# A change to a kernel

A Trainium2 kernel in raw Bass. Each change is traced through the code before it is run; then its result is given, and at the end why.

## The inputs

From the reference program:

~~~python
kernel_name = 'mk_seq_postln_d2_jaxref_r8_7576e4'
~~~

The reference program's inputs, by name, type and shape:

~~~text
L0_attn_x: float32 [2, 1024, 128]
L0_attn_W_K: float32 [16, 64, 128]
L0_attn_W_Q: float32 [16, 64, 128]
L0_attn_W_V: float32 [16, 64, 128]
L0_attn_W_O: float32 [128, 1024]
L0_ffn_W_r: float32 [128, 128]
L0_ffn_W_k: float32 [128, 128]
L0_ffn_W_v: float32 [128, 128]
L0_ffn_mu_r: float32 [128]
L0_ffn_mu_k: float32 [128]
L1_attn_bv_q: float32 [16, 8]
L1_attn_bv_k: float32 [16, 8]
L1_attn_bv_v: float32 [16, 8]
L1_ffn_Wr: float32 [128, 8]
L1_ffn_br: float32 [8]
L1_ffn_W1: float32 [8, 128, 128]
L1_ffn_b1: float32 [8, 128]
L1_ffn_W2: float32 [8, 128, 128]
L1_ffn_b2: float32 [8, 128]
~~~

## The kernel

This version passes the check below. Parts that the changes do not touch are left out, as marked.

~~~python
from contextlib import ExitStack
import concourse.bass as bass
from concourse import mybir
ALU = mybir.AluOpType
ACT = mybir.ActivationFunctionType
AX = mybir.AxisListType
F32 = mybir.dt.float32
F32R = mybir.dt.float32r
BF16 = mybir.dt.bfloat16
P = 128
B = 2
T = 1024
NB = T // P
HALF = 512
# ... lines 15 to 34 stand in the diff
        def sem(name):
# ... lines 36 to 50 stand in the diff
        e = [[sb(f"e{h}{n}", [P, T]) for n in range(RING)] for h in range(2)]
# ... lines 52 to 78 stand in the diff
        rec_ready = sem("rec_ready")
        v_scaled_ready = sem("v_scaled_ready")
# ... lines 81 to 395 stand in the diff
EPS = 1e-5
def norm_buffers(sb, sem, name):
    return {"stats": [sb(f"{name}_stats{n}", [P, GB, 6]) for n in range(2)],
            "moments": [sb(f"{name}_moments{n}", [P, GB, 2]) for n in range(2)],
            "std": [sb(f"{name}_std{n}", [P, GB]) for n in range(2)],
            "stats_ready": sem(f"{name}_stats_ready"), "variance_ready": sem(f"{name}_variance_ready"),
            "std_ready": sem(f"{name}_std_ready"), "inverse_ready": sem(f"{name}_inverse_ready")}
def norm_statistics(nc, dve, norm, g, y):
    stats, moments = norm["stats"][g % 2], norm["moments"][g % 2]
    for j in range(GB):
# ... lines 406 to 409 left out
def norm_root(nc, act, norm, g, eps):
    act.wait_ge(norm["variance_ready"], (g + 1) * GB)
    nc.scalar.activation(norm["std"][g % 2][:, :], norm["moments"][g % 2][:, :, 1], ACT.Sqrt,
                         bias=eps).then_inc(norm["std_ready"], 1)
def norm_apply(nc, dve, norm, g, y, out, ready):
# ... lines 415 to 418 left out
    for j in range(GB):
        last = nc.vector.tensor_scalar(out[:, j, :], y[:, j, :], moments[:, j, 0:1], std[:, j:j + 1],
                                       ALU.subtract, ALU.mult)
# ... lines 422 to 424 left out
QUAD = 4
QUADS = B * H1 // QUAD
PARTS = 3
STACK = 96
BLOCK_STEPS = [[0], [1], [2], [3], [4, 5], [6, 7]]
KEY_PIECES = {0: [(0, 0, 512), (512, 512, 512)], 1: [(128, 128, 384), (512, 512, 512)],
              2: [(256, 256, 256), (512, 512, 512)], 3: [(384, 384, 128), (512, 512, 512)],
              4: [(512, 512, 512)], 5: [(128, 640, 384)], 6: [(0, 768, 256)], 7: [(256, 896, 128)]}
SPAN = [(0, 1024), (128, 1024), (256, 1024), (384, 1024), (128, 1024), (0, 384)]
# ... lines 434 to 445 left out
def mix_and_sigmoid_attention(nc, psum, x_rows, wo, w_o_loaded, w_rkv, columns, sign_v, z_t, q_parts, k_parts, y3, acc_read, x3_ready, norm3, experts, last_part):
    with ExitStack() as ctx:
        def sb(name, shape, dt=F32):
            return ctx.enter_context(nc.sbuf_tensor("m_" + name, shape, dt))
        def sem(name):
            return ctx.enter_context(nc.semaphore("m_" + name))
        bank_a = [psum[:, g * HALF:(g + 1) * HALF] for g in range(GROUPS)]
        bank_b = [psum[:, (GROUPS + g) * HALF:(GROUPS + g + 1) * HALF] for g in range(GROUPS)]
        tiles = [psum[:, 2 * n * HALF:2 * (n + 1) * HALF] for n in range(SLOTS)]
# ... lines 455 to 460 left out
        def in_work(width=HALF):
# ... lines 462 to 482 left out
        k_stack = [sb(f"k{n}", [STACK, QUAD, T], BF16) for n in range(2)]
        values = [sb(f"v{n}", [P, NB, QUAD, 32]) for n in range(2)]
        x_loaded = sem("x_loaded")
# ... lines 486 to 497 left out
        v_psum = sem("v_psum")
# ... lines 499 to 503 left out
        high_ready = sem("high_ready")
# ... lines 505 to 508 left out
        parts_stored = [sem(f"parts_stored{b}") for b in range(B)]
# ... lines 510 to 518 left out
        stacked = [sem(f"stacked{n}") for n in range(2)]
        values_ready = sem("values_ready")
        scores_ready = sem("scores_ready")
# ... lines 522 to 528 left out
        ident, from_key_on = experts["consts"][:, P:2 * P], experts["consts"][:, 2 * P:3 * P]
# ... lines 530 to 533 left out
        def first(s):
            return isinstance(s, int) and s == 0
        def rows(g):
# ... lines 537 to 547 left out
        def _(sp):
            sp.dma_start(x1[:, :, :], x_rows).then_inc(x_loaded, 16)
            sp.dma_start(cols[:, 0:4], columns).then_inc(small_loaded, 16)
            sp.dma_start(sv[:, :], sign_v.partition_broadcast(P)).then_inc(small_loaded, 16)
            sp.dma_start(experts["consts"][:, :], experts["consts_dram"]).then_inc(small_loaded, 16)
# ... lines 553 to 561 left out
            def load(s, par):
                for r, q_src, k_src in stack_loads(s):
                    sp.dma_start(q_stack[par][r, :, :], q_src).then_inc(stacked[par], 16)
                    sp.dma_start(k_stack[par][r, :, :], k_src).then_inc(stacked[par], 16)
# ... lines 566 to 580 left out
            def body(s, par):
                sp.wait_ge(scores_ready, (s - 1) * NT)
                load(s, par)
# ... lines 584 to 588 left out
        def _(pool):
# ... lines 590 to 603 left out
        def _(pe):
            def project(g, half):
                for j in range(half * GB // 2, (half + 1) * GB // 2):
                    n = g * GB + j
                    for pair in range(PAIRS):
                        step = n // NB * PAIRS + pair
                        m = pe.matmul(bank_a[g][:, j * P:(j + 1) * P],
                                      z_t[:, step * T + n % NB * P:step * T + (n % NB + 1) * P], wo[:, pair, :],
                                      start=(pair == 0), stop=(pair == PAIRS - 1))
                if half == 1:
                    m.then_inc(out_ready, 1)
# ... lines 615 to 664 left out
            def scores(s, par, at):
                k, j = at // QUAD, at % QUAD
                tile = tiles[at % SLOTS]
                if not (first(s) and at < SLOTS):
                    pe.wait_ge(attn_ready, s * NT + (at - SLOTS + 1))
                for i in BLOCK_STEPS[k]:
                    keys = k_stack[par][:, j, i * P:(i + 1) * P]
                    for col, q0, width in KEY_PIECES[i]:
                        m = pe.matmul(tile[:, col:col + width], keys, q_stack[par][:, j, q0:q0 + width], start=True, stop=True)
                m.then_inc(scores_ready, 1)
            def weigh(s, par, k, piece):
                if k == 0 and piece == 0:
                    pe.wait_ge(values_ready, s + 1)
                if k == 0 and first(s):
                    pe.wait_ge(parts_ready, GROUPS)
                elif k == 0:
                    pe.wait_ge(acc_read[piece], s)
                if piece == 0:
                    pe.wait_ge(masked_ready, s * NT + (k + 1) * QUAD)
                i, (col, q0, width) = [(i, cut) for i in BLOCK_STEPS[k] for cut in KEY_PIECES[i]][piece]
                for j in range(QUAD):
                    m = pe.matmul(acc[32 * j:32 * j + 32, q0:q0 + width], values[par][:, i, j, :],
                                  a[j][k % RING1][:, col:col + width], start=(i == 0), stop=True,
                                  skip_group_check=True)
                if piece == 1:
                    m.then_inc(steps_done, 1)
            def body(s, par):
                if first(s):
                    pe.wait_ge(first_queries, LOADS // 2)
                    pe.wait_ge(first_keys, LOADS // 2)
                else:
                    pe.wait_ge(stacked[par], s * (LOADS // 2) + (LOADS // 2 if par else 0))
                for at in range(NT):
                    scores(s, par, at)
                    for back, k, piece in pieces_at(at):
                        if not (back and first(s)):
                            weigh(s - back, (par + back) % 2, k, piece)
# ... lines 702 to 713 left out
        def _(act):
            def transposed1(g):
                act.wait_ge(x1t_psum, g + 1)
                b, t0 = g // 2, g % 2 * HALF
# ... lines 718 to 721 left out
                for n, c in ((0, OMR), (1, OMK)):
                    nc.scalar.activation(mixed[n][g % 2], x1t[:, b, t0:t0 + HALF], ACT.Identity,
                                         scale=cols[:, c:c + 1]).then_inc(prev_ready, 1)
# ... lines 725 to 759 left out
            def body(s):
                for k in range(NS):
                    for j in range(QUAD):
                        at = k * QUAD + j
                        act.wait_ge(scores_ready, s * NT + (at + 1))
                        if not (first(s) and k < RING1) and j == 0:
                            act.wait_ge(steps_done, s * NS + (k - RING1 + 1))
                        c0, c1 = SPAN[k]
                        nc.scalar.activation(a[j][k % RING1][:, c0:c1], tiles[at % SLOTS][:, c0:c1], ACT.Sigmoid,
                                             scale=4.0 * DH1 ** -0.5).then_inc(attn_ready, 1)
# ... lines 770 to 949 left out
    def sb(name, shape, dt=F32):
        return ctx.enter_context(nc.sbuf_tensor("e_" + name, shape, dt))
    x = {"consts": sb("consts", [P, 3 * P + E1]), "consts_dram": consts,
         "w_router": sb("wr", [P, 32]), "b_router": sb("br", [P, E1]),
         "w1": z_t[:, 14 * T:15 * T], "w2": z_t[:, 15 * T:16 * T].rearrange("p (e d) -> p e d", e=E1), "b1": sb("b1", [P, E1]),
         "b2": sb("b2", [PAD, GB * P]),
         "w1_hi": sb("w1_hi", [P, E1 * P], F32R), "w1_lo": sb("w1_lo", [P, E1 * P], F32R)}
# ... lines 957 to 960 left out
def mixture_of_experts(nc, ctx, psum, experts, z_t, y3, acc_read, x3_ready, norm3, out):
    N = B * NB
    def sb(name, shape, dt=F32):
        return ctx.enter_context(nc.sbuf_tensor("e_" + name, shape, dt))
    def sem(name):
        return ctx.enter_context(nc.semaphore("e_" + name))
    bank = [psum[:, n * HALF:(n + 1) * HALF] for n in range(8)]
# ... lines 968 to 978 left out
    def two(name, shape, dt=F32):
        return [sb(f"{name}{n}", shape, dt) for n in range(2)]
    consts_f = experts["consts"]
    ident = consts_f[:, P:2 * P]
# ... lines 983 to 987 left out
    free = iter(range(0, QUAD * RING1 * T, HALF))
    def in_z_t(width=HALF):
# ... lines 990 to 1002 left out
    earlier = two("earlier", [P, E1], BF16)
# ... lines 1004 to 1018 left out
    exp_ready = sem("exp_ready")
# ... lines 1020 to 1051 left out
    def tensor_program(pe):
# ... lines 1053 to 1070 left out
        def places(g):
# ... lines 1072 to 1074 left out
            for back in range(1, GB):
                m = pe.matmul(at[:, back:GB, :], ones[:, :], chosen[g][:, 0:GB - back, :], start=False, stop=True,
                              skip_group_check=True)
            if g >= 1:
                pe.wait_ge(earlier_ready, g)
                m = pe.matmul(at, ones[:, :], earlier[g % 2][:, :].unsqueeze(1).broadcast_to([P, GB, E1]), start=False, stop=True,
                              skip_group_check=True)
# ... lines 1082 to 1090 left out
        def bias(g):
# ... lines 1092 to 1147 left out
    def scalar_program(act):
# ... lines 1149 to 1153 left out
        def exponentials(g):
            act.wait_ge(shifted_ready, g + 1)
            nc.scalar.activation(ex[g % 2][:, :, :], ex[g % 2][:, :, :], ACT.Exp).then_inc(exp_ready, 1)
# ... lines 1157 to 1161 left out
        def turned_weight(g):
# ... lines 1163 to 1165 left out
            nc.scalar.activation(weight_t[g % 2][:, :], weight_bank[g % 2], ACT.Copy).then_inc(weight_t_ready, 1)
        def copied_logits(g):
# ... lines 1168 to 1170 left out
            nc.scalar.activation(logits_t[g % 2][:, :], small_bank[g % 2][:, 0:P], ACT.Copy).then_inc(logits_t_ready, 1)
# ... lines 1172 to 1182 left out
        for step in range(GROUPS * E1):
# ... lines 1184 to 1187 left out
            nc.scalar.activation(hid[step % 2][:, :], hidden_bank[step % 2], ACT.Relu,
                                 bias=b1s[:, x:x + 1]).then_inc(hid_ready, 1)
# ... lines 1190 to 1203 left out
    def vector_program(dve):
        def wide(x):
# ... lines 1206 to 1212 left out
        def choose(g):
            p = g % 2
            dve.wait_ge(logits_psum, g + 1)
            nc.vector.tensor_tensor(logits[p][:, :, :], logits_bank[g % 2],
                                    br[:, :].unsqueeze(1).broadcast_to([P, GB, E1]), ALU.add).then_inc(routed[g], 1)
            dve.wait_ge(routed[g], 1)
            nc.vector.tensor_reduce(top[p][:, :], logits[p][:, :, :], AX.X, ALU.max).then_inc(routed[g], 1)
            dve.wait_ge(routed[g], 2)
            nc.vector.tensor_tensor(ex[p][:, :, :], logits[p][:, :, :], wide(top[p]), ALU.subtract).then_inc(shifted_ready, 1)
            nc.vector.tensor_tensor(tied[p][:, :, :], logits[p][:, :, :], wide(top[p]), ALU.is_equal).then_inc(routed[g], 1)
            dve.wait_ge(routed[g], 3)
            nc.vector.tensor_tensor(tied[p][:, :, :], tied[p][:, :, :],
                                    consts_f[:, 3 * P:3 * P + E1].unsqueeze(1).broadcast_to([P, GB, E1]), ALU.mult).then_inc(routed[g], 1)
            dve.wait_ge(routed[g], 4)
            nc.vector.tensor_reduce(top[p][:, :], tied[p][:, :, :], AX.X, ALU.max).then_inc(routed[g], 1)
            dve.wait_ge(routed[g], 5)
            nc.vector.tensor_tensor(chosen[g][:, :, :], tied[p][:, :, :], wide(top[p]), ALU.is_equal).then_inc(chosen_ready, 1)
        def scale(g):
            p = g % 2
            dve.wait_ge(exp_ready, g + 1)
            nc.vector.tensor_reduce(gate[p][:, :], ex[p][:, :, :], AX.X, ALU.add).then_inc(routed[g], 1)
# ... lines 1234 to 1238 left out
            nc.vector.tensor_tensor(gx[p][:, :, :], x3[:, rows(g), :], gate[p][:, :].unsqueeze(2).broadcast_to([P, GB, P]),
                                    ALU.mult).then_inc(gx_ready, 1)
        def accumulate(g):
# ... lines 1242 to 1245 left out
            nc.vector.tensor_reduce(group_sum[:, :], chosen[g][:, :, :].rearrange("p j e -> p e j"), AX.X,
                                    ALU.add).then_inc(group_summed, 1)
# ... lines 1248 to 1250 left out
            else:
                nc.vector.tensor_tensor(after[:, :], earlier[g % 2][:, :], group_sum[:, :], ALU.add).then_inc(earlier_ready, 1)
        def weigh(g):
            p = g % 2
            dve.wait_ge(places_psum, g + 1)
            nc.vector.tensor_scalar(placed[p][:, :, :], places_bank[g % 2], float(CAPACITY), None,
                                    ALU.is_lt).then_inc(routed[g], 1)
            dve.wait_ge(routed[g], 8)
            nc.vector.tensor_tensor(placed[p][:, :, :], placed[p][:, :, :], chosen[g][:, :, :], ALU.mult).then_inc(routed[g], 1)
            dve.wait_ge(routed[g], 9)
            nc.vector.tensor_tensor(weight[g][:, 0:GB * E1].rearrange("p (j e) -> p j e", j=GB), placed[p][:, :, :],
                                    wide(gate[p]), ALU.mult).then_inc(weight_ready, 1)
        def low_part(g):
            dve.wait_ge(gxt_high, g + 1)
            nc.vector.tensor_tensor(gxt_lo[g % 2][:, :], turned_bank[g % 2], gxt_hi[g % 2][:, :].bitcast(F32),
                                    ALU.subtract).then_inc(gxt_ready, 1)
        def begin(g):
            dve.wait_ge(bias_psum, g + 1)
            nc.vector.tensor_tensor(y[:, rows(g), :], blocks(turned_bank[g % 2]), x3[:, rows(g), :], ALU.add).then_inc(y_ready, 1)
# ... lines 1270 to 1302 left out
        for step in range(GROUPS * E1):
# ... lines 1304 to 1309 left out
            if x == 3 and g + 1 < GROUPS:
                weigh(g + 1)
# ... lines 1312 to 1317 left out
            for n, at in ((2, 2), (3, 9)):
                if step == at + 3:
                    choose(n)
                if step == at + 4:
                    scale(n)
                    if n + 1 < GROUPS:
                        accumulate(n)
        statistics4(GROUPS - 1)
        apply4(GROUPS - 1)
    return {"sync": sync_program, "gpsimd": gpsimd_program, "tensor": tensor_program, "scalar": scalar_program,
            "vector": vector_program}
def build(nc, a, out):
    q_parts = nc.dram_tensor("q_parts", (PARTS, P, B * T), BF16, kind="Internal").ap()
    k_parts = nc.dram_tensor("k_parts", (PARTS, P, B * T), BF16, kind="Internal").ap()
# ... lines 1332 to 1341 stand in the diff
        acc_read = [ctx.enter_context(nc.semaphore(f"acc_read{n}")) for n in range(2)]
        norm3 = norm_buffers(lambda name, shape: ctx.enter_context(nc.sbuf_tensor(name, shape, F32)),
                             lambda name: ctx.enter_context(nc.semaphore(name)), "norm3")
        last_part = mixture_of_experts(nc, ctx, psum, experts, z_t, y3, acc_read, x3_ready, norm3, out)
        mix_and_sigmoid_attention(nc, psum, a["x_rows"], wo, w_o_loaded, a["w_rkv"], a["columns"], a["sign_v"], z_t,
                                  q_parts, k_parts, y3, acc_read, x3_ready, norm3, experts, last_part)
def kernel(**inputs):
    import numpy as np
    import concourse.bacc as bacc
    from concourse.bass_utils import run_bass_kernel_spmd
    x = {name: np.asarray(value) for name, value in inputs.items()}
    def rows(y):
        return y.reshape(-1, P, y.shape[-1]).transpose(1, 0, 2)
    heads = np.stack([x["L0_attn_W_K"], x["L0_attn_W_Q"], x["L0_attn_W_V"]])
    e1 = x["L1_ffn_W1"].shape[0]
    arrays = {
        "x_t": x["L0_attn_x"].transpose(0, 2, 1).reshape(B * P, T),
        "x_rows": rows(x["L0_attn_x"]),
        "w_kq": heads[0:2].reshape(2, PAIRS, P, P).transpose(1, 3, 0, 2).reshape(PAIRS * P, 2 * P),
        "w_v": heads[2].reshape(PAIRS // 2, 2 * P, P).transpose(0, 2, 1).reshape(PAIRS // 2 * P, 2 * P),
        "w_o": x["L0_attn_W_O"].reshape(P, PAIRS, P).transpose(2, 1, 0),
        "w_rkv": np.stack([x["L0_ffn_W_r"].T, x["L0_ffn_W_k"].T, x["L0_ffn_W_v"].T], axis=1),
        "columns": np.stack([x["L0_ffn_mu_r"], x["L0_ffn_mu_k"], x["L1_attn_bv_q"].reshape(-1),
# ... lines 1365 to 1369 left out
        "b1": x["L1_ffn_b1"].T,
        "w2": x["L1_ffn_W2"].transpose(1, 0, 2),
        "b2": x["L1_ffn_b2"],
        "consts": np.concatenate([np.tril(np.ones((P, P))), np.eye(P), np.triu(np.ones((P, P))),
# ... lines 1374 to 1383 left out
~~~

## The check

Each version is built for the chip and then run in the instruction-level simulator with its race detector on. The run must end, and the outputs must be finite and agree with the reference within bounds. A version can fail by a data race, a semaphore race, a deadlock, NaN or inf, wrong values, a read of memory that it has not written, or a refusal by the build. The simulator fills memory that was never written with NaN and refuses most reads of bytes that still belong to an earlier tile.

## Change 1, to the kernel above

~~~diff
--- before.py
+++ after.py
@@ -15,20 +15,38 @@
 PAIRS = 8
 DH0 = 64
 STEPS = B * PAIRS
-TILES = [[(0, 7)], [(1, 7)], [(0, 6)], "k", "q", [(1, 6)], [(0, 5)], [(1, 5)], [(1, 4)], "v", [(1, 3), (1, 2)], [(0, 4)], [(0, 3), (0, 2)], [(0, 1), (0, 0)], [(1, 1), (1, 0)]]
 SLOTS = 3
-SCALE_AT = {2: [(1, 1), (1, 0), (0, 7)], 6: [(0, 6)], 8: [(0, 5)], 12: [(0, 4)], 13: [(0, 3), (0, 2)]}
-WEIGH_AT = {1: [(1, 3)], 2: [(1, 2)], 4: [(1, 1), (1, 0)], 6: [(0, 7)], 8: [(0, 6)], 12: [(0, 5)], 13: [(0, 4)]}
-COPY_AT = 4
-def left_over(table):
-    return [i for k in sorted(table) for back, i in table[k] if back]
-UNITS = [unit for tile in TILES if tile not in ("k", "q", "v") for unit in tile]
-UNIT_AT = {unit: n for n, unit in enumerate(UNITS)}
+RING = 5
+LARGEST = 3e38
+TILES = [(7,), "k", (6,), "q", (5,), (3,), (4,), "v", (2,), (1, 0)]
+INVERT_AT = {2: [(0, 7)], 5: [(0, 6)], 6: [(0, 5), (0, 3)], 9: [(0, 4)], 0: [(1, 2)], 1: [(1, 1), (1, 0)]}
+WEIGH_AT = {3: [(0, 7)], 5: [(0, 6)], 7: [(0, 5), (0, 3)], 9: [(0, 4)], 1: [(1, 2), (1, 1), (1, 0)]}
+COPY_AT = 2
+BLOCKS_AT = [i for what in TILES if what not in ("k", "q", "v") for i in what]
+PLACE = {i: n for n, i in enumerate(BLOCKS_AT)}
 PIECES = {7: [(0, 0, 512), (512, 512, 512)], 6: [(0, 0, 512), (512, 512, 384)],
-          5: [(128, 0, 384), (512, 384, 384)], 4: [(256, 0, 256), (512, 256, 384)],
-          3: [(0, 0, 512)], 2: [(512, 0, 384)], 1: [(0, 0, 256)], 0: [(512, 0, 256)]}
-RING = 4
-def softmax_attention(nc, psum, x_t, w_kq, w_v, consts, z_t, k_hi, w_o, w_o_loaded):
+          5: [(128, 0, 384), (512, 384, 384)], 4: [(256, 0, 256), (512, 256, 384)]}
+def has(s, what):
+    return what not in ("k", "q", "v") or s <= (STEPS - 3 if what == "v" else STEPS - 2)
+def slots_of():
+    at, users, free = {}, {}, 0
+    before = {}
+    fills = [(-1, "k"), (-1, "q"), (-2, "v"), (-1, "v")]
+    fills += [(s, what) for s in range(STEPS) for what in TILES if has(s, what)]
+    for fill in fills:
+        wide = 2 if isinstance(fill[1], tuple) and fill[1][0] >= 4 else 1
+        at[fill] = [(free + n) % SLOTS for n in range(wide)]
+        before[fill] = [(users[slot], n) for n, slot in enumerate(at[fill]) if slot in users]
+        for n, slot in enumerate(at[fill]):
+            users[slot] = (fill, n)
+        free += wide
+    return at, before
+SLOT_AT, USED_BEFORE = slots_of()
+def number(s, i, h):
+    return (s * NB + PLACE[i]) * 2 + h
+def place(s, i):
+    return s * NB + PLACE[i]
+def softmax_attention(nc, psum, x_t, w_kq, w_v, tril, z_t, wo, w_o, w_o_loaded):
     with ExitStack() as ctx:
         def sb(name, shape, dt=F32):
             return ctx.enter_context(nc.sbuf_tensor("a0_" + name, shape, dt))
@@ -36,15 +54,14 @@
             return ctx.enter_context(nc.semaphore("a0_" + name))
         tiles = [psum[:, 2 * n * HALF:2 * (n + 1) * HALF] for n in range(SLOTS)]
         z_acc = psum[:, 2 * SLOTS * HALF:]
+        x_raw = [z_t[:, (14 + b) * T:(15 + b) * T] for b in range(B)]
+        w_raw = z_t[:, 12 * T:12 * T + PAIRS * 2 * P]
+        wv_raw = z_t[:, 11 * T:12 * T]
+        tril_raw = z_t[:, 10 * T:10 * T + P]
         x_hi, x_lo = sb("x_hi", [P, B * T], F32R), sb("x_lo", [P, B * T], F32R)
-        w_raw = sb("w", [P, 2 * P])
-        w_hi, w_lo = sb("w_hi", [P, 2 * P], F32R), sb("w_lo", [P, 2 * P], F32R)
-        wv_raw = sb("wv", [P, 2 * P])
-        wv_hi, wv_lo = sb("wv_hi", [P, 2 * P], F32R), sb("wv_lo", [P, 2 * P], F32R)
-        xv_hi, xv_lo = sb("xv_hi", [P, HALF], F32R), sb("xv_lo", [P, HALF], F32R)
-        k_lo, q_hi, q_lo = (sb(n, [P, T], F32R) for n in ("k_lo", "q_hi", "q_lo"))
-        k_stack, qh_stack, ql_stack = ([[sb(f"{s}{n}{h}", [P, T], F32R) for h in range(2)] for n in range(2)]
-                                       for s in ("ks", "qh", "ql"))
+        w_hi, w_lo = sb("w_hi", [P, PAIRS * 2 * P], F32R), sb("w_lo", [P, PAIRS * 2 * P], F32R)
+        wv_hi, wv_lo = sb("wv_hi", [P, T], F32R), sb("wv_lo", [P, T], F32R)
+        k_hi, k_lo, q_hi, q_lo = ([sb(f"{name}{n}", [P, T], F32R) for n in range(2)] for name in ("kh", "kl", "qh", "ql"))
         V_SET = NB * 2 * P
         v_all = sb("v", [P, 2 * V_SET])
         v_scaled = [sb(f"vs{n}", [P, 2, DH0]) for n in range(RING)]
@@ -52,27 +69,22 @@
         row_min = sb("min", [P, 2, NB])
         row_sum = sb("sum", [P, 2, NB])
         row_rec = sb("rec", [P, NB, 2])
-        consts_f = e[0][2][:, 0:2 * P]
-        ident = sb("ident", [P, P], BF16)
-        above = sb("above", [P, P], BF16)
-        consts_loaded = sem("consts_loaded")
-        consts_ready = sem("consts_ready")
+        masks = sb("masks", [P, T], BF16)
+        x_loaded = [sem(f"x_loaded{b}") for b in range(B)]
         w_loaded = sem("w_loaded")
+        w_rest_loaded = sem("w_rest_loaded")
         wv_loaded = sem("wv_loaded")
-        xv_loaded = sem("xv_loaded")
-        x_loaded = [sem(f"x_loaded{b}") for b in range(B)]
+        tril_loaded = sem("tril_loaded")
+        masks_ready = sem("masks_ready")
         x_high_ready = sem("x_high_ready")
         x_low_ready = sem("x_low_ready")
         w_high_ready = sem("w_high_ready")
         w_low_ready = sem("w_low_ready")
-        wv_high_ready = sem("wv_high_ready")
-        wv_low_ready = sem("wv_low_ready")
         kq_psum = sem("kq_psum")
         v_psum = sem("v_psum")
         high_ready = sem("high_ready")
         low_ready = sem("low_ready")
         v_ready = sem("v_ready")
-        stacked = [sem(f"stacked{h}") for h in range(2)]
         scores_ready = sem("scores_ready")
         min_ready = sem("min_ready")
         exp_ready = sem("exp_ready")
@@ -81,315 +93,247 @@
         z_steps = sem("z_steps")
         z_copied = sem("z_copied")
         def ring_free(eng, s, i):
-            if not (isinstance(s, int) and 8 * s + 7 - i < RING):
-                eng.wait_ge(z_steps, s * 8 + (8 - i - RING))
-        def has(s, what):
-            return not isinstance(s, int) or s <= (STEPS - 3 if what == "v" else STEPS - 2)
+            if place(s, i) >= RING:
+                eng.wait_ge(z_steps, place(s, i) - RING + 1)
+        def tile_of(s, what, n=0):
+            return tiles[SLOT_AT[s, what][n]]
+        def scored(s, what, i, h):
+            w = (i + 1) * P
+            if i >= 4:
+                return tile_of(s, what, h)[:, PIECES[i][0][0]:PIECES[i][0][0] + w]
+            col = h * HALF + sum((j + 1) * P for j in what[:what.index(i)])
+            return tile_of(s, what)[:, col:col + w]
         block = ctx.enter_context(nc.Block())
         @block.sync
         def _(sp):
-            x_raw = e[0][0][:, :], e[0][1][:, :]
-            def load_w(n):
-                if not (isinstance(n, int) and n == 0):
-                    sp.wait_ge(w_low_ready, n)
-                sp.dma_start(w_raw[:, :], w_kq[bass.ds(n % PAIRS * P, P), :]).then_inc(w_loaded, 16)
-            def load_wv(n):
-                if not (isinstance(n, int) and n == 0):
-                    sp.wait_ge(wv_low_ready, n)
-                sp.dma_start(wv_raw[:, :], w_v[bass.ds(n // 2 % (PAIRS // 2) * P, P), :]).then_inc(wv_loaded, 16)
-            def load_xv(v):
-                sp.wait_ge(v_psum, v)
-                at = bass.ds(v // PAIRS * T + v % 2 * HALF, HALF)
-                sp.dma_start(xv_hi[:, :].bitcast(F32), x_hi[:, at].bitcast(F32)).then_inc(xv_loaded, 16)
-                sp.dma_start(xv_lo[:, :].bitcast(F32), x_lo[:, at].bitcast(F32)).then_inc(xv_loaded, 16)
-            def stack(n, par):
-                heads = [(h, slice(h * DH0, (h + 1) * DH0)) for h in range(2)]
-                sp.wait_ge(low_ready, n * 2 + 1)
-                for h, rows in heads:
-                    for half, part in ((slice(0, DH0), k_hi), (slice(DH0, P), k_lo)):
-                        sp.dma_start(k_stack[par][h][half, :].bitcast(F32), part[rows, :].bitcast(F32)).then_inc(stacked[h], 16)
-                sp.wait_ge(low_ready, n * 2 + 2)
-                for h, rows in heads:
-                    for half in (slice(0, DH0), slice(DH0, P)):
-                        sp.dma_start(qh_stack[par][h][half, :].bitcast(F32), q_hi[rows, :].bitcast(F32)).then_inc(stacked[h], 16)
-                        sp.dma_start(ql_stack[par][h][half, :].bitcast(F32), q_lo[rows, :].bitcast(F32)).then_inc(stacked[h], 16)
-            def body(s, par):
-                stack(s + 1, 1 - par)
-                load_w(s + 2)
-                if par == 1:
-                    load_wv(s + 3)
-                load_xv(s + 3)
-            load_w(0)
+            pairs = w_kq.rearrange("(n p) c -> p n c", p=P)
+            w_parts = w_raw.rearrange("p (n c) -> p n c", c=2 * P)
+            sp.dma_start(w_parts[:, 0:1, :], pairs[:, 0:1, :]).then_inc(w_loaded, 16)
             sp.dma_start(x_raw[0], x_t[0:P, :]).then_inc(x_loaded[0], 16)
-            load_wv(0)
-            sp.dma_start(consts_f, consts).then_inc(consts_loaded, 16)
+            sp.dma_start(wv_raw.rearrange("p (n c) -> p n c", c=2 * P), w_v.rearrange("(n p) c -> p n c", p=P)).then_inc(wv_loaded, 16)
+            sp.dma_start(tril_raw, tril).then_inc(tril_loaded, 16)
             sp.dma_start(x_raw[1], x_t[P:2 * P, :]).then_inc(x_loaded[1], 16)
-            load_w(1)
-            stack(0, 0)
-            load_wv(2)
-            load_xv(2)
-            body(0, 0)
-            with sp.Fori(0, STEPS // 2 - 2) as u:
-                body(u * 2 + 1, 1)
-                body(u * 2 + 2, 0)
-            stack(STEPS - 2, 0)
-            load_w(STEPS - 1)
-            stack(STEPS - 1, 1)
-            for h in range(2):
-                sp.wait_ge(stacked[h], STEPS * 96)
-            sp.dma_start(k_hi[:, :].bitcast(F32), w_o.rearrange("p n d -> p (n d)")).then_inc(w_o_loaded, 16)
+            sp.dma_start(w_parts[:, 1:, :], pairs[:, 1:, :]).then_inc(w_rest_loaded, 16)
+            sp.dma_start(wo[:, :, :], w_o).then_inc(w_o_loaded, 16)
         @block.tensor
         def _(pe):
             def project(n, what, tile):
-                if what == "k":
-                    pe.wait_ge(w_low_ready, n + 1)
                 c = "kq".index(what)
-                cs = slice(c * P, (c + 1) * P)
+                cs = slice((n % PAIRS * 2 + c) * P, (n % PAIRS * 2 + c + 1) * P)
                 for c0 in (0, HALF):
-                    at = bass.ds(n // PAIRS * T + c0, HALF)
+                    at = slice(n // PAIRS * T + c0, n // PAIRS * T + c0 + HALF)
                     pe.matmul(tile[:, c0:c0 + HALF], w_hi[:, cs], x_hi[:, at], start=True, stop=False)
                     pe.matmul(tile[:, c0:c0 + HALF], w_hi[:, cs], x_lo[:, at], start=False, stop=False)
                     m = pe.matmul(tile[:, c0:c0 + HALF], w_lo[:, cs], x_hi[:, at], start=False, stop=True)
                 m.then_inc(kq_psum, 1)
-            def project_values(v, half, x_parts, tile):
-                pe.wait_ge(wv_low_ready, v + (2 - half))
-                if x_parts is XV:
-                    pe.wait_ge(xv_loaded, v * 32 - 32)
+            def project_values(v, tile):
+                cs = slice(v // 2 % (PAIRS // 2) * 2 * P, (v // 2 % (PAIRS // 2) + 1) * 2 * P)
                 for i in range(NB // 2):
-                    hi, lo = (x[:, i * P:(i + 1) * P] for x in x_parts)
+                    t0 = v // PAIRS * T + (v % 2 * NB // 2 + i) * P
+                    hi, lo = (x[:, t0:t0 + P] for x in (x_hi, x_lo))
                     out = tile[:, i * 2 * P:(i + 1) * 2 * P]
-                    pe.matmul(out, hi, wv_hi[:, :], start=True, stop=False)
-                    pe.matmul(out, hi, wv_lo[:, :], start=False, stop=False)
-                    m = pe.matmul(out, lo, wv_hi[:, :], start=False, stop=True)
+                    pe.matmul(out, hi, wv_hi[:, cs], start=True, stop=False)
+                    pe.matmul(out, hi, wv_lo[:, cs], start=False, stop=False)
+                    m = pe.matmul(out, lo, wv_hi[:, cs], start=False, stop=True)
                 m.then_inc(v_psum, 1)
-            XV = (xv_hi, xv_lo)
-            def scores(par, unit, tile):
-                h, i = unit
-                keys = k_stack[par][h][:, i * P:(i + 1) * P]
-                pieces = PIECES[i]
-                for col, q0, n in pieces:
-                    out = tile[:, col:col + n]
-                    diagonal = (col, q0, n) == pieces[-1]
-                    pe.matmul(out, keys, qh_stack[par][h][:, q0:q0 + n], start=True, stop=False)
-                    if diagonal:
-                        diag = col + i * P - q0
-                        pe.matmul(tile[:, diag:diag + P], ident[:, :], above[:, :], start=False, stop=False,
-                                  skip_group_check=True)
-                    m = pe.matmul(out, keys, ql_stack[par][h][:, q0:q0 + n], start=False, stop=True)
-                m.then_inc(scores_ready, 1)
+            def scores(s, what):
+                par = s % 2
+                for i in what:
+                    keys = slice(i * P, (i + 1) * P)
+                    out = [scored(s, what, i, h) for h in range(2)]
+                    pieces = PIECES[i] if i >= 4 else [(0, 0, (i + 1) * P)]
+                    for n, (col, q0, width) in enumerate(pieces):
+                        cut = slice(col - pieces[0][0], col - pieces[0][0] + width)
+                        for k_part, q_part in ((k_hi, q_hi), (k_hi, q_lo), (k_lo, q_hi)):
+                            for h in range(2):
+                                rows = slice(h * DH0, (h + 1) * DH0)
+                                m = pe.matmul(out[h][:, cut], k_part[par][rows, keys], q_part[par][rows, q0:q0 + width],
+                                              start=(k_part is k_hi and q_part is q_hi), stop=(k_part is k_lo))
+                                if k_part is k_lo and n == len(pieces) - 1:
+                                    m.then_inc(scores_ready, 1)
             def weigh(s, i):
-                pe.wait_ge(v_scaled_ready, s * 8 + (8 - i))
-                if i == NB - 1 and not (isinstance(s, int) and s == 0):
+                pe.wait_ge(v_scaled_ready, place(s, i) + 1)
+                if PLACE[i] == 0 and s > 0:
                     pe.wait_ge(z_copied, s)
-                w = (i + 1) * P
+                w, n = (i + 1) * P, place(s, i) % RING
                 for c0, c1 in ((0, min(w, HALF)), (HALF, w)):
                     if c1 <= c0:
                         continue
                     for h in range(2):
-                        m = pe.matmul(z_acc[h * DH0:(h + 1) * DH0, c0:c1], v_scaled[i % RING][:, h, :],
-                                      e[h][i % RING][:, c0:c1], start=(i == NB - 1),
+                        m = pe.matmul(z_acc[h * DH0:(h + 1) * DH0, c0:c1], v_scaled[n][:, h, :],
+                                      e[h][n][:, c0:c1], start=(PLACE[i] == 0),
                                       stop=True, skip_group_check=True)
                 m.then_inc(z_steps, 1)
-            def tile_free(s, k):
-                k -= SLOTS
-                while True:
-                    if k < 0:
-                        s, k = s - 1, k + len(TILES)
-                    if isinstance(s, int) and s < 0:
-                        return
-                    if TILES[k] not in ("k", "q", "v") or has(s, TILES[k]):
-                        break
-                    k -= SLOTS
-                if TILES[k] == "v":
-                    pe.wait_ge(v_ready, s + 3)
-                elif TILES[k] in ("k", "q"):
-                    pe.wait_ge(low_ready, (s + 1) * 2 + 1 + "kq".index(TILES[k]))
+            def tile_free(s, what):
+                for ((t, user), n), _ in USED_BEFORE[s, what]:
+                    if user == "v":
+                        pe.wait_ge(v_ready, t + 3)
+                    elif user in ("k", "q"):
+                        pe.wait_ge(low_ready, (t + 1) * 2 + 1 + "kq".index(user))
+                    else:
+                        pe.wait_ge(exp_ready, number(t, user[-1], n if user[0] >= 4 else 1) + 1)
+            def fill(s, what):
+                tile_free(s, what)
+                if what == "v":
+                    project_values(s + 2, tile_of(s, what))
+                elif what in ("k", "q"):
+                    if s == 0:
+                        pe.wait_ge(w_low_ready, 3)
+                    if s == PAIRS - 1:
+                        pe.wait_ge(x_low_ready, 2)
+                    project(s + 1, what, tile_of(s, what))
                 else:
-                    pe.wait_ge(exp_ready, s * 16 + UNIT_AT[TILES[k][-1]] + 1)
-            def body(s, par):
+                    if what == TILES[0]:
+                        pe.wait_ge(low_ready, s * 2 + 2)
+                    scores(s, what)
+            pe.wait_ge(w_low_ready, 1)
+            pe.wait_ge(x_low_ready, 1)
+            fill(-1, "k")
+            fill(-1, "q")
+            pe.wait_ge(w_low_ready, 2)
+            fill(-2, "v")
+            fill(-1, "v")
+            for s in range(STEPS):
                 for k, what in enumerate(TILES):
-                    tile = tiles[k % SLOTS]
-                    if what not in ("k", "q", "v"):
-                        tile_free(s, k)
-                        if k < 2:
-                            pe.wait_ge(stacked[k], s * 96 + 96)
-                        for unit in what:
-                            scores(par, unit, tile)
-                    elif has(s, what):
-                        tile_free(s, k)
-                        if what == "v":
-                            project_values(s + 2, par, XV, tile)
-                        else:
-                            project(s + 1, what, tile)
+                    if has(s, what):
+                        if what == "v" and s + 2 == PAIRS:
+                            pe.wait_ge(x_low_ready, 2)
+                        fill(s, what)
                     for back, i in WEIGH_AT.get(k, []):
-                        if not (back and isinstance(s, int) and s == 0):
+                        if s - back >= 0:
                             weigh(s - back, i)
-            pe.wait_ge(x_low_ready, 1)
-            project(0, "k", tiles[0])
-            project(0, "q", tiles[1])
-            project_values(0, 0, (x_hi, x_lo), tiles[2])
-            pe.wait_ge(low_ready, 1)
-            project_values(1, 1, (x_hi[:, HALF:], x_lo[:, HALF:]), tiles[0])
-            pe.wait_ge(low_ready, 2)
-            pe.wait_ge(v_ready, 2)
-            pe.wait_ge(consts_ready, 1)
-            body(0, 0)
-            with pe.Fori(0, STEPS // 2 - 2) as u:
-                body(u * 2 + 1, 1)
-                body(u * 2 + 2, 0)
-            for s in range(STEPS - 3, STEPS):
-                body(s, s % 2)
-            for i in left_over(WEIGH_AT):
-                weigh(STEPS - 1, i)
+            for k in sorted(WEIGH_AT):
+                for back, i in WEIGH_AT[k]:
+                    if back:
+                        weigh(STEPS - 1, i)
         @block.scalar
         def _(act):
-            def high(n, what, tile):
+            def high(n, what):
                 c = "kq".index(what)
                 act.wait_ge(kq_psum, n * 2 + (1 + c))
-                if what == "k" and not (isinstance(n, int) and n == 0):
-                    act.wait_ge(stacked[0], n * 96)
-                    act.wait_ge(stacked[1], n * 96)
+                tile = tile_of(n - 1, what)
                 if what == "k":
-                    nc.scalar.activation(k_hi[:, :], tile[:, :], ACT.Copy).then_inc(high_ready, 1)
+                    nc.scalar.activation(k_hi[n % 2][:, :], tile[:, :], ACT.Copy).then_inc(high_ready, 1)
                 else:
-                    nc.scalar.activation(q_hi[:, :], tile[:, :], ACT.Copy, scale=-DH0 ** -0.5).then_inc(high_ready, 1)
-            def split_weights(n):
-                act.wait_ge(w_loaded, n * 16 + 16)
-                if not (isinstance(n, int) and n == 0):
-                    act.wait_ge(kq_psum, n * 2)
-                nc.scalar.activation(w_hi[:, :], w_raw[:, :], ACT.Copy).then_inc(w_high_ready, 1)
-            def split_value_weights(n):
-                act.wait_ge(wv_loaded, n * 8 + 16)
-                if not (isinstance(n, int) and n == 0):
-                    act.wait_ge(v_psum, n)
-                nc.scalar.activation(wv_hi[:, :], wv_raw[:, :], ACT.Copy).then_inc(wv_high_ready, 2)
-            def values(v, half, tile):
+                    nc.scalar.activation(q_hi[n % 2][:, :], tile[:, :], ACT.Copy, scale=-DH0 ** -0.5).then_inc(high_ready, 1)
+            def values(v):
                 act.wait_ge(v_psum, v + 1)
-                if not (isinstance(v, int) and v - half <= 2):
-                    act.wait_ge(v_scaled_ready, (v - half - 2) * 8)
-                at = bass.ds(v // 2 % 2 * V_SET + half * (V_SET // 2), V_SET // 2)
-                nc.scalar.activation(v_all[:, at], tile[:, :], ACT.Copy).then_inc(v_ready, 1)
-            def exponentials(s, unit, tile):
-                h, i = unit
-                n = UNIT_AT[unit]
+                first = v - v % 2
+                if first > 2:
+                    act.wait_ge(v_scaled_ready, (first - 2) * NB)
+                at = v // 2 % 2 * V_SET + v % 2 * (V_SET // 2)
+                nc.scalar.activation(v_all[:, at:at + V_SET // 2], tile_of(v - 2, "v")[:, :], ACT.Copy).then_inc(v_ready, 1)
+            def exponentials(s, what, i):
                 ring_free(act, s, i)
-                act.wait_ge(min_ready, s * 16 + (n + 1))
-                w, col = (i + 1) * P, PIECES[i][0][0]
-                nc.scalar.activation(e[h][i % RING][:, 0:w], tile[:, col:col + w], ACT.Exp, bias=row_min[:, h, i:i + 1],
-                                     scale=-1.0, accum_out=row_sum[:, h, i:i + 1]).then_inc(exp_ready, 1)
+                for h in range(2):
+                    act.wait_ge(min_ready, number(s, what[-1], h) + 1)
+                    nc.scalar.activation(e[h][place(s, i) % RING][:, 0:(i + 1) * P], scored(s, what, i, h), ACT.Exp,
+                                         bias=row_min[:, h, i:i + 1], scale=-1.0,
+                                         accum_out=row_sum[:, h, i:i + 1]).then_inc(exp_ready, 1)
             def copy_z(s):
-                act.wait_ge(z_steps, s * 8 + 8)
-                nc.scalar.activation(z_t[:, bass.ds(s * T, T)], z_acc[:, :], ACT.Copy).then_inc(z_copied, 1)
-            def body(s, par):
-                if has(s, "k"):
-                    split_weights(s + 1)
-                if has(s, "v") and par == 0:
-                    split_value_weights(s + 2)
-                for k, what in enumerate(TILES):
-                    tile = tiles[k % SLOTS]
-                    if what not in ("k", "q", "v"):
-                        for unit in what:
-                            exponentials(s, unit, tile)
-                    elif what == "v" and has(s, what):
-                        values(s + 2, par, tile)
-                    elif what != "v" and has(s, what):
-                        high(s + 1, what, tile)
-                    if k == COPY_AT and not (isinstance(s, int) and s == 0):
-                        copy_z(s - 1)
+                act.wait_ge(z_steps, s * NB + NB)
+                nc.scalar.activation(z_t[:, s * T:(s + 1) * T], z_acc[:, :], ACT.Copy).then_inc(z_copied, 1)
             def split_x(b):
                 act.wait_ge(x_loaded[b], 16)
-                nc.scalar.activation(x_hi[:, b * T:(b + 1) * T], e[0][b][:, :], ACT.Copy).then_inc(x_high_ready, 1)
-            split_weights(0)
+                nc.scalar.activation(x_hi[:, b * T:(b + 1) * T], x_raw[b], ACT.Copy).then_inc(x_high_ready, 1)
+            act.wait_ge(w_loaded, 16)
+            nc.scalar.activation(w_hi[:, 0:2 * P], w_raw[:, 0:2 * P], ACT.Copy).then_inc(w_high_ready, 1)
             split_x(0)
-            split_value_weights(0)
-            high(0, "k", tiles[0])
-            high(0, "q", tiles[1])
-            values(0, 0, tiles[2])
-            values(1, 1, tiles[0])
-            split_x(1)
-            act.wait_ge(x_low_ready, 2)
-            act.wait_ge(consts_ready, 1)
-            body(0, 0)
-            with act.Fori(0, STEPS // 2 - 2) as u:
-                body(u * 2 + 1, 1)
-                body(u * 2 + 2, 0)
-            for s in range(STEPS - 3, STEPS):
-                body(s, s % 2)
+            act.wait_ge(wv_loaded, 16)
+            nc.scalar.activation(wv_hi[:, :], wv_raw, ACT.Copy).then_inc(w_high_ready, 1)
+            high(0, "k")
+            high(0, "q")
+            values(0)
+            values(1)
+            act.wait_ge(w_rest_loaded, 16)
+            nc.scalar.activation(w_hi[:, 2 * P:], w_raw[:, 2 * P:], ACT.Copy).then_inc(w_high_ready, 1)
+            for s in range(STEPS):
+                for k, what in enumerate(TILES):
+                    if what == "v" and has(s, what):
+                        values(s + 2)
+                    elif what in ("k", "q") and has(s, what):
+                        high(s + 1, what)
+                    elif what not in ("k", "q", "v"):
+                        for i in what:
+                            exponentials(s, what, i)
+                    if k == COPY_AT and s > 0:
+                        copy_z(s - 1)
+                    if k == 4 and s == 0:
+                        split_x(1)
             copy_z(STEPS - 1)
         @block.vector
         def _(dve):
-            def low(n, what, tile):
+            def low(n, what):
                 c = "kq".index(what)
                 dve.wait_ge(high_ready, n * 2 + (1 + c))
+                tile = tile_of(n - 1, what)
                 if what == "k":
-                    nc.vector.tensor_tensor(k_lo[:, :], tile[:, :], k_hi[:, :].bitcast(F32), ALU.subtract).then_inc(low_ready, 1)
+                    nc.vector.tensor_tensor(k_lo[n % 2][:, :], tile[:, :], k_hi[n % 2][:, :].bitcast(F32),
+                                            ALU.subtract).then_inc(low_ready, 1)
                 else:
-                    nc.vector.scalar_tensor_tensor(q_lo[:, :], tile[:, :], -DH0 ** -0.5, q_hi[:, :].bitcast(F32), ALU.mult,
-                                                   ALU.subtract).then_inc(low_ready, 1)
-            def split_weights(n):
-                dve.wait_ge(w_high_ready, n + 1)
-                nc.vector.tensor_tensor(w_lo[:, :], w_raw[:, :], w_hi[:, :].bitcast(F32), ALU.subtract).then_inc(w_low_ready, 1)
-            def split_value_weights(n):
-                dve.wait_ge(wv_high_ready, n + 2)
-                nc.vector.tensor_tensor(wv_lo[:, :], wv_raw[:, :], wv_hi[:, :].bitcast(F32),
-                                        ALU.subtract).then_inc(wv_low_ready, 2)
-            def minimum(s, unit, tile):
-                h, i = unit
-                dve.wait_ge(scores_ready, s * 16 + (UNIT_AT[unit] + 1))
-                w, col = (i + 1) * P, PIECES[i][0][0]
-                nc.vector.tensor_reduce(row_min[:, h, i:i + 1], tile[:, col:col + w], AX.X, ALU.min).then_inc(min_ready, 1)
+                    nc.vector.scalar_tensor_tensor(q_lo[n % 2][:, :], tile[:, :], -DH0 ** -0.5, q_hi[n % 2][:, :].bitcast(F32),
+                                                   ALU.mult, ALU.subtract).then_inc(low_ready, 1)
+            def minimum(s, what, i):
+                w = (i + 1) * P
+                for h in range(2):
+                    dve.wait_ge(scores_ready, number(s, what[-1], h) + 1)
+                    here = scored(s, what, i, h)
+                    nc.vector.tensor_tensor_reduce(here, here, masks[:, T - w:T], 1.0, LARGEST, ALU.add, ALU.min,
+                                                   row_min[:, h, i:i + 1]).then_inc(min_ready, 1)
             def invert_sums(s, i):
-                dve.wait_ge(exp_ready, s * 16 + (max(UNIT_AT[(0, i)], UNIT_AT[(1, i)]) + 1))
-                if not (isinstance(s, int) and s == 0):
-                    dve.wait_ge(v_scaled_ready, s * 8 - i)
+                dve.wait_ge(exp_ready, number(s, i, 1) + 1)
+                if s > 0:
+                    dve.wait_ge(v_scaled_ready, place(s - 1, i) + 1)
                 nc.vector.reciprocal(row_rec[:, i, :], row_sum[:, :, i]).then_inc(rec_ready, 1)
-            def body(s, par):
+            def split_x(b):
+                dve.wait_ge(x_high_ready, b + 1)
+                nc.vector.tensor_tensor(x_lo[:, b * T:(b + 1) * T], x_raw[b], x_hi[:, b * T:(b + 1) * T].bitcast(F32),
+                                        ALU.subtract).then_inc(x_low_ready, 1)
+            nc.vector.memset(masks[:, 0:T - P], 0.0).then_inc(masks_ready, 1)
+            dve.wait_ge(w_high_ready, 1)
+            nc.vector.tensor_tensor(w_lo[:, 0:2 * P], w_raw[:, 0:2 * P], w_hi[:, 0:2 * P].bitcast(F32),
+                                    ALU.subtract).then_inc(w_low_ready, 1)
+            split_x(0)
+            dve.wait_ge(w_high_ready, 2)
+            nc.vector.tensor_tensor(wv_lo[:, :], wv_raw, wv_hi[:, :].bitcast(F32), ALU.subtract).then_inc(w_low_ready, 1)
+            dve.wait_ge(tril_loaded, 16)
+            nc.vector.tensor_scalar(masks[:, T - P:T], tril_raw, -1e30, 1e30, ALU.mult, ALU.add).then_inc(masks_ready, 1)
+            dve.wait_ge(masks_ready, 2)
+            low(0, "k")
+            low(0, "q")
+            dve.wait_ge(w_high_ready, 3)
+            nc.vector.tensor_tensor(w_lo[:, 2 * P:], w_raw[:, 2 * P:], w_hi[:, 2 * P:].bitcast(F32),
+                                    ALU.subtract).then_inc(w_low_ready, 1)
+            for s in range(STEPS):
                 for k, what in enumerate(TILES):
-                    tile = tiles[k % SLOTS]
                     if what in ("k", "q"):
                         if has(s, what):
-                            low(s + 1, what, tile)
+                            low(s + 1, what)
                     elif what != "v":
-                        for unit in what:
-                            minimum(s, unit, tile)
-                    if k == 0 and has(s, "k"):
-                        split_weights(s + 1)
-                    if k == 0 and has(s, "v") and par == 0:
-                        split_value_weights(s + 2)
-                    for back, i in SCALE_AT.get(k, []):
-                        if not (back and isinstance(s, int) and s == 0):
+                        for i in what:
+                            minimum(s, what, i)
+                    for back, i in INVERT_AT.get(k, []):
+                        if s - back >= 0:
                             invert_sums(s - back, i)
-            def split_x(b):
-                dve.wait_ge(x_high_ready, b + 1)
-                nc.vector.tensor_tensor(x_lo[:, b * T:(b + 1) * T], e[0][b][:, :], x_hi[:, b * T:(b + 1) * T].bitcast(F32),
-                                        ALU.subtract).then_inc(x_low_ready, 1)
-            split_weights(0)
-            split_x(0)
-            split_value_weights(0)
-            dve.wait_ge(consts_loaded, 16)
-            nc.vector.tensor_copy(ident[:, :], consts_f[:, P:2 * P])
-            nc.vector.tensor_scalar(above[:, :], consts_f[:, 0:P], -1e30, 1e30, ALU.mult, ALU.add).then_inc(consts_ready, 1)
-            low(0, "k", tiles[0])
-            low(0, "q", tiles[1])
-            split_x(1)
-            body(0, 0)
-            for s in range(1, STEPS):
-                body(s, s % 2)
-            for i in left_over(SCALE_AT):
-                invert_sums(STEPS - 1, i)
+                    if k == 5 and s == 0:
+                        split_x(1)
+            for k in sorted(INVERT_AT):
+                for back, i in INVERT_AT[k]:
+                    if back:
+                        invert_sums(STEPS - 1, i)
         @block.gpsimd
         def _(pool):
             def scale_values(s, i):
+                n = place(s, i) % RING
                 ring_free(pool, s, i)
-                pool.wait_ge(rec_ready, s * 8 + (8 - i))
-                if i == NB - 1:
-                    pool.wait_ge(v_ready, s + (2 - s % 2))
+                pool.wait_ge(rec_ready, place(s, i) + 1)
+                if PLACE[i] == 0:
+                    pool.wait_ge(v_ready, s // 2 * 2 + 2)
                 at = s // 2 % 2 * V_SET + (i * 2 + s % 2) * P
-                nc.gpsimd.tensor_tensor(v_scaled[i % RING][:, :, :],
-                                        v_all[:, at:at + P].rearrange("p (h d) -> p h d", h=2),
+                nc.gpsimd.tensor_tensor(v_scaled[n][:, :, :], v_all[:, at:at + P].rearrange("p (h d) -> p h d", h=2),
                                         row_rec[:, i, :].unsqueeze(2).broadcast_to([P, 2, DH0]), ALU.mult).then_inc(v_scaled_ready, 1)
             for s in range(STEPS):
-                for i in range(NB - 1, -1, -1):
+                for i in BLOCKS_AT:
                     scale_values(s, i)
 GB = HALF // P
 GROUPS = B * NB // GB
@@ -1332,10 +1276,9 @@
     with ExitStack() as ctx:
         psum = ctx.enter_context(nc.psum_tensor("psum", [P, 8 * HALF], F32))
         z_t = ctx.enter_context(nc.sbuf_tensor("z_t", [P, STEPS * T], F32))
-        k_hi = ctx.enter_context(nc.sbuf_tensor("k_hi", [P, T], F32R))
+        wo = ctx.enter_context(nc.sbuf_tensor("wo", [P, PAIRS, P], F32))
         w_o_loaded = ctx.enter_context(nc.semaphore("w_o_loaded"))
-        softmax_attention(nc, psum, a["x_t"], a["w_kq"], a["w_v"], a["consts"][:, 0:2 * P], z_t, k_hi, a["w_o"], w_o_loaded)
-        wo = k_hi[:, :].bitcast(F32).rearrange("p (n d) -> p n d", d=P)
+        softmax_attention(nc, psum, a["x_t"], a["w_kq"], a["w_v"], a["consts"][:, 0:P], z_t, wo, a["w_o"], w_o_loaded)
         y3 = z_t[:, QUAD * RING1 * T:QUAD * RING1 * T + B * T].rearrange("p (n d) -> p n d", d=P)
         experts = expert_buffers(nc, ctx, z_t, a["consts"], a["w_router"], a["b_router"], a["w1"], a["b1"], a["w2"], a["b2"])
         x3_ready = ctx.enter_context(nc.semaphore("x3_ready"))
~~~

### Trace

1. Hunks in order.
- Constants: RING 4 to 5, new TILES, INVERT_AT, WEIGH_AT, static slot allocation in `slots_of`, numbering in `number` and `place`.
- Buffers: x, w, wv and tril raws become views of `z_t`. Split weights are kept whole, k/q hi/lo are double buffered, stacks are removed, `masks` is added.
- Semaphores: stacked, xv, wv-high/low and consts go. w_rest, tril and masks arrive.
- Programs: sync only loads. PE and ACT loops are unrolled. Masking moves from a PE matmul to `tensor_tensor_reduce` on DVE.
- build: `wo` becomes its own [P, 8, P] tensor.

2. Does it fit? Bytes per partition:
- z_t 65536, wo 4096, x_hi/x_lo 16384, w_hi/w_lo 16384, wv_hi/wv_lo 8192;
- eight k/q tensors 32768, v 16384, v_scaled 2560, e 2·5·4096 = 40960;
- masks 2048, three small 192.

The sum is 205504. The Trainium skill's SBUF page gives about 208 KiB usable, so about 7,300 bytes remain. The expert buffers are allocated after the call returns.

3. Slots by hand. The preamble puts k(-1) in 0, q(-1) in 1, v(-2) in 2, v(-1) in 0.
- Step 0: (7) in 1,2; k 0; (6) 1,2; q 0; (5) 1,2; (3) 0; (4) 1,2; v 0; (2) 1; (1,0) 2.
- Step 1: (7) in 0,1, then k in 2. Each step uses 14 slots, so step 2 starts at 2 and (7) takes 2,0.

`USED_BEFORE` is filled in the same order in which PE calls `fill`. In the last steps `has` removes the same fills in both. For v(-1) over k(-1) the wait is low_ready 1; (0,(7)) waits low_ready 2 and v_ready -2+3 = 1; k(0) waits v_ready 2. Each matches its reader's increment.

4. Can a narrow tile let two engines into one bank? Head h lies at `h * HALF`, its own bank. For (1,0), head 0 holds block 1 at 0:256 and block 0 at 256:384. `minimum` waits `number(s, what[-1], h) + 1`, so block 1 head 0 waits for block 0 head 0, the last PE write to that bank. `exponentials` uses the same number on min_ready. Reuse waits for exp of head 1 of the last block. Wide tiles give each head a slot, and the reuse wait names head n. No overlap survives.

5. Accumulation groups. The h loop is inside the part loop, so two groups are open together, but in different banks. The heads use row tiles 0:64 and 64:128. The PSUM page warns against different row tiles in one bank; within one fill each scores bank sees one head, and reuse by the other head, like the return to K=128 use, passes through a reader's wait. In (1,0), block 0's start clears bits after block 1 has stopped. Block 5's second piece gives cut 384:768 against queries 384:768, width 768 in all. Block 4 gives 0:256 and 256:640.

6. z accumulation. PE weighs 7 (k=3), 6 (5), 5 and 3 (7), 4 (9), then 2,1,0 at the next k=1. That is BLOCKS_AT = 7,6,5,3,4,2,1,0. DVE inverts in the same order: 7 at k=2, 6 at 5, 5 and 3 at 6, 4 at 9, then 2 at next k=0, 1 and 0 at k=1. Pool iterates BLOCKS_AT. Block 7 starts both banks for both heads, after `z_copied` reaches s. The final loops supply 2,1,0 of step 15.

7. Is there a cycle over the ring? In a middle step s, exp(7) needs z_steps 8s-4, met by weighing block 3 of s-1. exp(6) needs 8s-3 (block 4). exp(5), (3), (4) need 8s-2, 8s-1, 8s, from weighs at k=1. Those need inverts at DVE k=0 (block 2) and k=1 (blocks 1 and 0), the latter behind low(s+1,k), behind ACT high(s+1,k), behind only exp(7). exp(2) needs 8s+1: weigh 7 at PE k=3, which needs copy_z(s-1) at ACT k=2 and the invert at DVE k=2, after scores 6 already issued. exp(1) needs 8s+2 (k=5) and exp(0) 8s+3 (k=7). Every chain points backwards. At s=0, exp(2) waits 1, met at k=3. At s=15 the k and q fills vanish, but WEIGH_AT and INVERT_AT run outside the `has` test.

8. Startup. DVE waits w_high_ready 2 and tril before low(0,k). ACT reaches the second w_high increment without PE. PE waits w_low_ready 2 before v, and v(-1) waits low(0,k), which needs only the first projection. The third weight split follows values(1); PE needs it only at fill(0,k), and (7) was issued earlier. split_x(1) at ACT k=4 and DVE k=5 precede v=8 at s=6, where `x_low_ready` 2 is waited.

9. Who overwrites the raw inputs in `z_t`? copy_z(10) covers tril, 11 wv, 12-13 w, 14-15 x. Their DVE reads precede masks, w_low_ready 3 and x_low_ready 2, all upstream of those copies through PE waits. copy_z(15) meets x_raw[1] only after `pe.wait_ge(x_low_ready, 2)`. No copied z range 0..9 touches a raw.

10. k/q double buffers. high(s+1) writes parity (s+1)%2, last read by scores(s-1). kq_psum of project(s+1) follows those matmuls, and the TensorE page states that matmuls complete in program order. k_lo and q_lo follow high_ready. PE waits low_ready 2s+2 before scores.

11. Single-copy statistics.
- row_sum: exp(s,i) waits z_steps place-4, beyond place(s-1,i), whose weigh implies its reciprocal.
- row_rec: the invert waits for v_scaled of place(s-1,i).
- row_min: scores(s,7) already waits for exp of block 2 or later in step s-1, past block 7's exp; later blocks sit behind later exps.
- v_all: values(4) waits v_scaled 16, both steps of set 0, reached by DVE k=1 of step 2, before ACT k=7.

12. The new mask. `masks[:, T - w:T]` puts the triangle on the last 128 columns, relative i·P, where the removed `diag` matmul put it. tril·(-1e30)+1e30 is 0 or 1e30, and exp(-1e30 + min) is 0. The op has one PSUM and one SBUF input and a 4-byte PSUM output, which the PSUM page allows. LARGEST 3e38 is a finite seed for min. The Trainium skill does not give the builder's argument order for `tensor_tensor_reduce`; that stays a residual risk. DVE waits masks_ready 2 before reading its own mask.

13. Values and wo. `at` for values gives half v%2 with blocks 4·(v%2)+i, matching `(i * 2 + s % 2) * P`. Weights use v//2%4. `wo` receives w_o in [P, 8, P], one increment of 16 as before, and is read as `wo[:, pair, :]`. The later wait on `w_o_loaded` is left out, but the increment total is unchanged.

14. Weighing. No ordering or value fault was found. The riskiest new access is the in-place PSUM write by DVE in the bank shared by blocks 1 and 0, closed by `dve.wait_ge(scores_ready, number(s, what[-1], h) + 1)`. The remaining doubt is the builder's view of the fused reduce and unseen uses of removed names. The forecast is a pass.

Verdict before the run: it passes the check (chance of passing: 84 in 100).

### Result

The version passed the check. It also gave the right result on a Trainium2 chip.

## Why change 1 passed

A near version failed with a data race:

~~~text
PsumBankConflict: PSUM bank conflict (core 0): DVE READ(psum) and the earlier PE WRITE(psum) both use PSUM bank 4, partitions 0-31, and nothing orders them: the earlier instruction is PE instruction #145 and engine DVE is only synchronized with PE instructions through #139.
Prior Instruction I-230 :  PE Matmult out=[dt.float32@psum_set+2304:[[4096, 128], [1, 128]]] in=[dt.float32r@a0_qh0_set:[[1024, 64], [1, 128]], dt.float32r@a0_kl0_set:[[1024, 64], [1, 128]]] start_tensor_calc=False stop_tensor_calc=True tile_size=(64, 128) tile_position=(0, 0)  update:S[a0_scores_ready]++1
[cut]
~~~

From that version to this one:

~~~diff
--- before.py
+++ after.py
@@ -227,5 +227,5 @@
                 ring_free(act, s, i)
                 for h in range(2):
-                    act.wait_ge(min_ready, number(s, i, h) + 1)
+                    act.wait_ge(min_ready, number(s, what[-1], h) + 1)
                     nc.scalar.activation(e[h][place(s, i) % RING][:, 0:(i + 1) * P], scored(s, what, i, h), ACT.Exp,
                                          bias=row_min[:, h, i:i + 1], scale=-1.0,
@@ -277,5 +277,5 @@
                 w = (i + 1) * P
                 for h in range(2):
-                    dve.wait_ge(scores_ready, number(s, i, h) + 1)
+                    dve.wait_ge(scores_ready, number(s, what[-1], h) + 1)
                     here = scored(s, what, i, h)
                     nc.vector.tensor_tensor_reduce(here, here, masks[:, T - w:T], 1.0, LARGEST, ALU.add, ALU.min,
~~~

The weak place is the pair `(1, 0)`. In `scored`, head 0 puts block 1 in columns 0:256 and block 0 in 256:384 of one bank. PE fills both blocks back to back, so a count for block 1 alone leaves block 0's matmuls in flight. `dve.wait_ge(scores_ready, number(s, what[-1], h) + 1)` makes DVE wait for block 0 of the same head, the last PE write there. At s=0, head 0, that is 15, where `number(s, i, h) + 1` gives 13.

The message shows this: `psum_set+2304` is 2048 + 256, bank 4, which is slot 2, head 0, block 0. PE #145 is its closing `kl0`·`qh0` matmul, while DVE is synchronized only through #139. The DVE access is likely block 1's minimum, head 0.

The ACT line has the same form: min_ready 15 means DVE has also finished block 0 in that bank before ACT reads it. Without it, ACT could meet DVE there (not run separately).

The deciding rule is in the message and in the Trainium skill's PSUM page: engines must be kept apart by bank and 32-partition quadrant, disjoint columns not excepted. On a chip the near version would risk `PSUM_COLLISION` and wrong data (not run).

The trace in hindsight. Step 4 decided it: it found the two blocks in one bank and quoted the `what[-1]` waits of both DVE and ACT; step 14 named that DVE wait as the guard of the riskiest access. The slot walk, the 205504-byte sum with about 7,300 left, the ring counts and v_scaled 16 all recount. Step 12's open point, the argument order of `tensor_tensor_reduce`, is settled by the passing run and the correct result on the chip. Step 13's `w_o_loaded` wait and step 14's unseen uses of removed names rested on left-out lines; the run shows no fault there.

To carry over. When several score blocks are packed into one PSUM bank, check that every reader on another engine waits for the last write to that bank, and that the next engine waits for the last access of the one before, rather than for its own columns only.
